# Layer 0: the copy of the transposed adjacency sums from PSUM into the weighted-row wall moves from the vector engine to the scalar engine

A Trainium2 kernel in raw Bass, reviewed for correctness before it was run.

## The reference

~~~python
import numpy as np
import jax
import jax.numpy as jnp
def _softmax(x, axis=-1):
    return jax.nn.softmax(x, axis=axis)
def _gelu(x):
    return jax.nn.gelu(x, approximate=True)
def _silu(x):
    return jax.nn.silu(x)
def _sigmoid(x):
    return jax.nn.sigmoid(x)
def _layernorm(x, axis=-1, eps=1e-05):
    m = jnp.mean(x, axis=axis, keepdims=True)
    v = jnp.var(x, axis=axis, keepdims=True)
    return (x - m) / jnp.sqrt(v + eps)
def _scatter_add(tgt, idx, src, axis=0):
    return tgt.at[idx].add(src)
def _segment_sum(src, seg, n):
    return jax.ops.segment_sum(src, seg, n)
kernel_name = 'mk_gnn_preln_d2_gnn_r8_0fe3b5'
def setup_inputs(seed: int=0):
    np.random.seed(seed)
    _w = jnp.asarray
    def _rec_inputs():
        import jax
        import jax.numpy as jnp
        _gk = jax.random.key(seed)
        x = -0.0005121 + 1.001 * jax.random.normal(jax.random.fold_in(_gk, 1), (6250, 64), jnp.float32)
        src = jax.random.randint(jax.random.fold_in(_gk, 2), (200000,), 0, 6250, jnp.int32)
        dst = jnp.minimum((6250 * jax.random.uniform(jax.random.fold_in(_gk, 3), (200000,)) ** 2.0).astype(jnp.int32), 49999)
        _o = jnp.argsort(dst, stable=True)
        src = src[_o]
        dst = dst[_o]
        edge_attr_64 = -2.25437e-05 + 0.999858 * jax.random.normal(jax.random.fold_in(_gk, 12), (200000, 64), jnp.float32)
        edge_weight = jax.random.uniform(jax.random.fold_in(_gk, 13), (200000,), jnp.float32, 0.0, 1)
        return (x, src, dst, edge_attr_64, edge_weight)
    x, src, dst, edge_attr_64, edge_weight = _rec_inputs()
    def _L0_gnn_setup():
        import jax, jax.numpy as jnp
        import numpy as np
        N_NODES = 6250
        N_EDGES = 100000
        D_IN = 64
        D_OUT = 64
        key = jax.random.key(seed)
        k_x, k_src, k_dst, k_w, k_b = jax.random.split(key, 5)
        x = jax.random.normal(k_x, (N_NODES, D_IN), dtype=jnp.float32)
        edge_src = jax.random.randint(k_src, (N_EDGES,), 0, N_NODES, dtype=jnp.int64)
        edge_dst = jax.random.randint(k_dst, (N_EDGES,), 0, N_NODES, dtype=jnp.int64)
        edge_w = jnp.ones((N_EDGES,), dtype=jnp.float32)
        W = jax.random.normal(k_w, (D_IN, D_OUT), dtype=jnp.float32) * (1.0 / np.sqrt(D_IN))
        b = jax.random.normal(k_b, (D_OUT,), dtype=jnp.float32) * 0.01
        return {'x': x, 'edge_src': edge_src, 'edge_dst': edge_dst, 'edge_w': edge_w, 'W': W, 'b': b}
    _L0_gnn_all = _L0_gnn_setup()
    _L0_gnn_in = {k: v for k, v in _L0_gnn_all.items() if k in ('W', 'b')}
    del _L0_gnn_all
    def _L1_gnn_setup():
        import jax, jax.numpy as jnp
        import numpy as np
        N_NODES = 12500
        N_EDGES = 125000
        D_NODE = 64
        D_EDGE = 64
        key = jax.random.key(seed)
        ks = jax.random.split(key, 8)
        node_features = jax.random.normal(ks[0], (N_NODES, D_NODE), dtype=jnp.float32)
        edge_features = jax.random.normal(ks[1], (N_EDGES, D_EDGE), dtype=jnp.float32)
        src = jax.random.randint(ks[2], (N_EDGES,), 0, N_NODES)
        tgt = jax.random.randint(ks[3], (N_EDGES,), 0, N_NODES)
        fan_msg = D_NODE + D_EDGE
        W_msg = jax.random.uniform(ks[4], (fan_msg, D_NODE), dtype=jnp.float32, minval=-1.0 / np.sqrt(fan_msg), maxval=1.0 / np.sqrt(fan_msg))
        b_msg = jnp.zeros((D_NODE,), dtype=jnp.float32)
        W_upd = jax.random.uniform(ks[5], (D_NODE, D_NODE), dtype=jnp.float32, minval=-1.0 / np.sqrt(D_NODE), maxval=1.0 / np.sqrt(D_NODE))
        b_upd = jnp.zeros((D_NODE,), dtype=jnp.float32)
        eps = jnp.zeros((1,), dtype=jnp.float32)
        return {'node_features': node_features, 'edge_features': edge_features, 'W_msg': W_msg, 'b_msg': b_msg, 'W_upd': W_upd, 'b_upd': b_upd, 'eps': eps, 'src': src, 'tgt': tgt}
    _L1_gnn_all = _L1_gnn_setup()
    _L1_gnn_in = {k: v for k, v in _L1_gnn_all.items() if k in ('W_msg', 'b_msg', 'W_upd', 'b_upd', 'eps')}
    del _L1_gnn_all
    return {'x': x, 'src': src, 'dst': dst, 'edge_attr_64': edge_attr_64, 'edge_weight': edge_weight, 'L0_gnn_W': _L0_gnn_in['W'], 'L0_gnn_b': _L0_gnn_in['b'], 'L1_gnn_W_msg': _L1_gnn_in['W_msg'], 'L1_gnn_b_msg': _L1_gnn_in['b_msg'], 'L1_gnn_W_upd': _L1_gnn_in['W_upd'], 'L1_gnn_b_upd': _L1_gnn_in['b_upd'], 'L1_gnn_eps': _L1_gnn_in['eps']}
def reference(x, src, dst, edge_attr_64, edge_weight, L0_gnn_W, L0_gnn_b, L1_gnn_W_msg, L1_gnn_b_msg, L1_gnn_W_upd, L1_gnn_b_upd, L1_gnn_eps):
    import jax
    import jax.numpy as jnp
    def _L0_gnn_ref(x, edge_src, edge_dst, edge_w, W, b):
        import jax, jax.numpy as jnp
        import numpy as np
        N_NODES = 6250
        N_EDGES = 100000
        D_IN = 64
        D_OUT = 64
        h = x @ W + b
        msgs = edge_w[:, None] * h[edge_src]
        agg = jax.ops.segment_sum(msgs, edge_dst, num_segments=N_NODES)
        deg = jax.ops.segment_sum(edge_w, edge_dst, num_segments=N_NODES)
        agg = agg / (deg[:, None] + 1e-06)
        return jax.nn.relu(agg)
    def _L1_gnn_ref(node_features, edge_features, W_msg, b_msg, W_upd, b_upd, eps, src, tgt):
        import jax, jax.numpy as jnp
        import numpy as np
        N_NODES = 12500
        N_EDGES = 125000
        D_NODE = 64
        D_EDGE = 64
        src_feats = node_features[src]
        msg_in = jnp.concatenate([src_feats, edge_features], axis=-1)
        messages = jax.nn.gelu(msg_in @ W_msg + b_msg)
        agg = jax.ops.segment_sum(messages, tgt, num_segments=node_features.shape[0])
        h = (1.0 + eps) * node_features + agg
        out = jax.nn.gelu(h @ W_upd + b_upd)
        return out
    h = jnp.maximum(_layernorm(x, axis=-1), 0.0)
    x = x + _L0_gnn_ref(h, src, dst, edge_weight, L0_gnn_W, L0_gnn_b)
    h = jnp.maximum(_layernorm(x, axis=-1), 0.0)
    x = x + _L1_gnn_ref(h, edge_attr_64, L1_gnn_W_msg, L1_gnn_b_msg, L1_gnn_W_upd, L1_gnn_b_upd, L1_gnn_eps, src, dst)
    return x
_drawn_inputs = setup_inputs
def setup_inputs(seed=0):
    import zlib
    import numpy as np
    out = dict(_drawn_inputs(seed))
    spreads = {'L1_gnn_b_msg': (0.0, 0.1), 'L1_gnn_b_upd': (0.0, 0.382)}
    factors = {'edge_weight': 3.58, 'L0_gnn_b': 8.0}
    for name, (base, spread) in spreads.items():
        noise = np.random.default_rng([zlib.crc32(name.encode()), seed]).standard_normal(out[name].shape)
        drawn = base * np.exp(spread * noise) if base else spread * noise
        out[name] = jnp.asarray(drawn.astype(out[name].dtype))
    for name, factor in factors.items():
        out[name] = (out[name] * factor).astype(out[name].dtype)
    return out
~~~

## The kernel before

This version passed the check below.

Parts that the change does not touch are left out, as marked.

~~~python
import concourse.bass as bass
from concourse import mybir
from contextlib import ExitStack
from dataclasses import dataclass
@dataclass(frozen=True)
class Zone:
    index: int
    first: int
    end: int
    JA: int
    WT: int
    WP: int
    tiles_before: int
    gathers_before: int
    slots: int
    J: int
    KH: int
    KW: int
    @property
    def JH(self):
        return self.J - self.JA
    @property
# ... lines 23 to 27 left out
    @property
    def group_cols(self):
        return self.JA * self.WT
    @property
# ... lines 32 to 38 left out
    def gathered(self, b):
        return b * self.JH + (self.gathers_before - self.first * self.JH)
    def gathered_half(self, h):
        return h * self.JH + (self.gathers_before // 2 - self.first // 2 * self.JH)
def two_layer_gnn(
    nc: bass.Bass,
# ... lines 45 to 57 left out
):
# ... lines 59 to 65 left out
    ALU = mybir.AluOpType
    ACT = mybir.ActivationFunctionType
    AX = mybir.AxisListType
    N, D = x.shape
    E = src.shape[0]
    P = 128
    NB = -(-N // P)
    FULL = N // P
    TAIL = N - FULL * P
    KB = 7
    UNITS = NB // KB
    assert UNITS * KB == NB and FULL == NB - 1 and TAIL > 0
    KD = KB * D
    J = 8
    G = P * J
    SLOTS = 4
    NG = -(-E // G)
    NG = -(-NG // SLOTS) * SLOTS
    BODIES = NG // SLOTS
    LAST = NG - 1
    assert (NG - 1) * G < E <= NG * G
    TWICE = NG * G - E
    assert TWICE % J == 0
    WIN = 72
    MAXW = -(-N // WIN)
    DA = D + 1
    HALF = (P, NG - P)
    ROWS2 = (HALF[1] - 1) // 16 * 16
    LN_EPS = 1e-5
    DEG_EPS = 1e-6
    KH = 2
    KW = -(-NB // KH)
    BANKS1 = 4
    ZONES, STRETCHES = [], []
    for bodies, ja, wt, wp, kh in ((8, 5, 3, 1, 1), (8, 5, 4, 1, 1), (8, 5, 6, 1, 2), (8, 4, 8, 1, 2),
                                   (BODIES - 32, 4, 10, 2, 2)):
        before = ZONES[-1] if ZONES else None
        ZONES.append(Zone(len(ZONES), before.end if before else 0, (before.end if before else 0) + bodies, ja, wt, wp,
                          before.tile(before.end) if before else 0, before.gathered(before.end) if before else 0,
                          SLOTS, J, kh, -(-NB // kh)))
    assert ZONES[-1].end == BODIES
    SET = J // 2
    assert all(z.JH <= SET and z.first % 2 == 0 and z.gathers_before % 2 == 0 for z in ZONES)
    JA = max(z.JA for z in ZONES)
    JH = max(z.JH for z in ZONES)
    RING = max(z.ring for z in ZONES)
    TILES = max(z.tiles for z in ZONES)
    COLS = max(z.cols for z in ZONES)
    GCOLS = max(z.group_cols for z in ZONES)
    RCOLS = max(z.ring * z.KW * z.WT for z in ZONES)
    HCOLS = max(z.ring * (z.KH * P + z.KW * z.WT) for z in ZONES)
    SCOLS = max(z.KH * P + z.WP * z.KW * z.WT for z in ZONES)
    assert all(z.KH * z.KW * z.WT <= 512 and z.KW * z.WT <= KH * P and z.KH in (1, KH) and z.tiles % BANKS1 == 0 and z.cols <= 512 and z.group_cols <= P
               and z.first * SLOTS % 32 == 0 for z in ZONES) and KH * P <= 256 and JA * P <= TWICE
    def zone_of(b):
        return next((z for z in ZONES if z.first <= b < z.end), None)
    for b in range(BODIES):
        zones = tuple(zone_of(b + i) for i in range(3))
        if STRETCHES and STRETCHES[-1][2] == zones:
            STRETCHES[-1][1] = b + 1
        else:
            STRETCHES.append([b, b + 1, zones])
    KA = KB
    NA = UNITS
    SPAN = KA * P
    PICKS = 2
    J0 = J - PICKS
    GATHERED = ZONES[-1].gathered_half((BODIES + 1) // 2)
    BANKS = (3, 5)
    SPLIT = 2
    ROUND_STEPS = 10 + TILES
    h0_table = nc.dram_tensor("h0_table", (N, D), fp32, kind="Internal").ap()
    p1_table = nc.dram_tensor("p1_table", (N, D), fp32, kind="Internal").ap()
    keys = nc.dram_tensor("keys", (KB, NG, PICKS * P), i16, kind="Internal").ap()
    least = nc.dram_tensor("least", (JA, NG), fp32, kind="Internal").ap()
    QB = (KB + 1) // 2
    BANK = 512
    assert QB * P == BANK and KB * DA <= BANK
    CONSTS = 7
    ctx = ExitStack()
    with ctx:
        def sb(name, shape, dt=fp32):
            return ctx.enter_context(nc.sbuf_tensor(name, shape, dt))
        def sem(name):
            return ctx.enter_context(nc.semaphore(name))
# ... lines 151 to 163 left out
        with nc.sbuf_tensor("adj", [P, KH * KW, COLS], fp32) as adj:
            for z in ZONES:
                kind = fp32 if z.WP == 1 else f32r
                with nc.sbuf_tensor(f"hot_p{z.index}", [P, z.ring, z.KH * P], kind) as hot_p[z.index], \
                        nc.sbuf_tensor(f"hot_c{z.index}", [P, z.ring, z.KW * z.WT], kind) as hot_hi[z.index]:
# ... lines 169 to 203 left out
        with nc.sbuf_tensor("src_raw", [P, 2, G], i32) as src_raw, nc.sbuf_tensor("dst_raw", [P, 2, G], i32) as dst_raw:
            pass
        for z in ZONES:
            if z.WP == 2:
                with nc.sbuf_tensor(f"hot_lo{z.index}", [P, z.ring, z.KW * z.WT], f32r) as hot_lo[z.index]:
                    pass
        hot_rest = sb("hot_rest", [P, RCOLS])
        for z in ZONES:
            kind = fp32 if z.WP == 1 else f32r
            with nc.sbuf_tensor(f"slow_p{z.index}", [P, z.KH * P], kind) as slow_p[z.index], \
                    nc.sbuf_tensor(f"slow_hi{z.index}", [P, z.KW * z.WT], kind) as slow_hi[z.index]:
                if z.WP == 2:
                    with nc.sbuf_tensor(f"slow_lo{z.index}", [P, z.KW * z.WT], kind) as slow_lo[z.index]:
# ... lines 217 to 265 left out
        dw = sb("dw", [P, SLOTS, 2, J + 1])
        onehot = sb("onehot", [P, SLOTS * (JH + 1) * WIN])
        hots1 = [onehot[:, i * (JH + 1) * WIN:(i + 1) * (JH + 1) * WIN].rearrange("p (j w) -> p j w", w=WIN)
                 for i in range(SLOTS)]
        spare = h_sb[:, :, :].rearrange("p n d -> p (n d)")
# ... lines 271 to 273 left out
        msgs += [spare[:, 2 * J * WIN + i * J * D:2 * J * WIN + (i + 1) * J * D] for i in range(2)]
        wall = room[:, 0:SLOTS * (JH + 1) * DA].rearrange("p (s j f) -> p s j f", s=SLOTS, j=JH + 1)
        wrows = [wall[:, s, :, :] for s in range(SLOTS)]
        tick = sb("tick", [1, SLOTS])
        ps = ctx.enter_context(nc.psum_tensor("ps", [P, 8, 512], fp32))
# ... lines 279 to 290 left out
        psX = ps[:, 5, :]
        psY = ps[:, 6, 0:SLOTS * DA].rearrange("p (s f) -> p s f", f=DA)
        s_w = sem("weights_loaded")
        s_x = [sem(f"x_loaded{u}") for u in range(UNITS)]
# ... lines 295 to 351 left out
        s_wdm = sem("tile_targets_compared")
        s_sum = sem("adjacency_sums_transposed")
        s_sumc = sem("adjacency_rows_ready")
        s_sv = sem("round_step")
        s_st = sem("round_tile_onehots_ready")
# ... lines 357 to 391 left out
        def _(sp):
            for one in (s_prow, s_sumTc, s_sumc):
                sp.sem_inc(one, 1)
            for one in s_used:
# ... lines 396 to 472 left out
            def load_ea(g, s):
                at = E - G if isinstance(g, int) and g == LAST else g * G
                v = edge_attr[bass.ds(at, G), :].rearrange("(j p) d -> p j d", j=J)
                sp.dma_start(ea[:, s, :].rearrange("p (j d) -> p j d", j=J), v).then_inc(s_ea[s], 16)
# ... lines 477 to 501 left out
        def _(pool):
# ... lines 503 to 517 left out
            for layer, table in ((0, h0_table), (1, p1_table)):
# ... lines 519 to 534 left out
                def half_gathers(z, b, p):
                    gathers(b + 1, b + 1, range(p * SET, p * SET + z.JH), p)
                if layer == 0:
                    for z in ZONES:
# ... lines 539 to 548 left out
        def _(act):
            def copy_dw(layer, g, slot, z=None):
                if layer == 0:
                    nc.scalar.copy(dw[:, slot, 1, 0:z.JH].unsqueeze(2), w_tab[:, z.JA:J, bass.ds(g, 1)])
                    nc.scalar.copy(dw[:, slot, 0, 0:z.JH + 1].unsqueeze(2),
                                   dst_tab[:, z.JA:J + 1, bass.ds(g, 1)]).then_inc(s_dw[layer], 1)
                else:
                    nc.scalar.copy(dw[:, slot, 0, 0:J].unsqueeze(2),
                                   dst_tab[:, 0:J, bass.ds(g, 1)]).then_inc(s_dw[layer], 1)
            def copy_scal(g, s):
                nc.scalar.copy(scal[:, s, :, :], adj_tab[:, bass.ds(g, 1), :, :].rearrange(
                    "p g q j -> p (g q) j")).then_inc(s_scal, 1)
            def copy_idx(g, s):
                nc.scalar.copy(idx[:, s, :].unsqueeze(2), src_tab[:, :, bass.ds(g, 1)]).then_inc(s_idx[s], 1)
            def copy_half_idx(z, b, p, s):
                nc.scalar.copy(idx[:, s, p * SET:p * SET + z.JH].unsqueeze(2),
                               src_tab[:, z.JA:J, bass.ds(b * SLOTS + s, 1)]).then_inc(s_idx[s], 1)
            def square(layer, u):
# ... lines 567 to 575 left out
            def high(u):
                nc.scalar.copy(parts[:, 0, :, u, :], unit(h_sb, u)).then_inc(s_hi, 1)
            def take(first, to, done):
                for half in range(2):
                    r = HALF[half]
                    act.wait_ge(s_tr, first + half + 1)
                    for m in range(2):
                        last = nc.scalar.copy(
                            to[:, 4 * m:4 * m + 4, half * P:half * P + r],
                            psR[half][:, m, :].rearrange("p (j g) -> p j g", g=P)[:, :, 0:r])
                    last.then_inc(done, 1)
            for u in range(UNITS + 1):
                if u < UNITS:
                    square(0, u)
                if u:
                    root(0, u - 1)
            take(0, src_tab, s_srct)
            act.wait_ge(s_srct, 2)
            for p in range(2):
                for s in range(SLOTS):
                    copy_half_idx(ZONES[0], p, p, s)
            for half in range(2):
                r = HALF[half]
                act.wait_ge(s_key, half + 1)
                for k in range(KB):
                    last = nc.scalar.activation(src_last[0:r, half, k, :, :], key[0:r, half, :, :], ACT.Copy,
                                                bias=-float(k * P))
                last.then_inc(s_last, 1)
            take(2, dst_tab, s_dwt)
            take(4, w_tab, s_dwt)
            act.wait_ge(s_dwt, 4)
            act.wait_ge(s_scan, 1)
            nc.scalar.copy(w_hi, w_tab[:, 0:JA, :]).then_inc(s_whi, 1)
            act.wait_ge(s_tables, 1)
            for s in range(3):
                copy_scal(s, s)
            for s in range(2):
                copy_dw(0, s, s, ZONES[0])
            def copy_block(z, b, t):
                act.wait_ge(s_block, z.tile(b) + (t + 1 + RING))
                nc.scalar.copy(adj[:, 0:z.KH * z.KW, t * z.WT:(t + 1) * z.WT],
                               psA[t % BANKS1][:, 0:z.KH * z.KW * z.WT].rearrange(
                    "p (k w) -> p k w", w=z.WT)).then_inc(s_adj, 1)
            def copy_blocks(z, b, s, more):
                for j in range(z.JA):
                    copy_block(z, b, s * z.JA + j)
                if more:
                    act.wait_ge(s_tile, z.tile(b) + s * z.JA)
                    copy_scal(b * SLOTS + (s + 3), (s + 3) % SLOTS)
            def copy_sums(z, b):
                act.wait_ge(s_sumT, b + 1)
                nc.scalar.copy(xs[:, 0:z.cols], psX[:, 0:z.cols]).then_inc(s_sumTc, 1)
            def hot(layer, b, s):
                act.wait_ge(s_dw[layer], b * SLOTS + (s + 1))
                act.wait_ge(s_done, b * SLOTS + (layer * NG + s + 1))
                for j in range(J):
                    last = nc.scalar.activation(hots[s][:, j, :], iota[:, :], ACT.Abs, scale=-1.0,
                                                bias=dw[:, s, 0, j:j + 1])
                last.then_inc(s_dist[layer], 1)
                act.wait_ge(s_dist[layer], b * SLOTS + (s + 1))
                nc.scalar.activation(hots[s], hots[s], ACT.Relu, scale=-1.0,
                                     bias=1.0).then_inc(s_oh[layer], 1)
            for s in range(SLOTS):
                copy_blocks(ZONES[0], 0, s, True)
            def weigh(z, b, h, p, s, ahead, further):
                act.wait_ge(s_gat[p][s], z.gathered_half(h) * 16 + 16 * z.JH)
                if further:
                    copy_half_idx(further, b + 2, p, s)
                elif not ahead:
                    copy_idx(s, s)
                act.wait_ge(s_dw[0], b * SLOTS + (s + 1))
                act.wait_ge(s_done, b * SLOTS + (s + 1))
                for j in range(z.JH):
                    last = nc.scalar.activation(wrows[s][:, j, :], rows[:, s, p * SET + j, :], ACT.Copy,
                                                scale=dw[:, s, 1, j:j + 1])
                last.then_inc(s_used[s], 1)
            def next_dw(z, b, s):
                act.wait_ge(s_done, b * SLOTS + (s + 1))
                copy_dw(0, b * SLOTS + s, s % SLOTS, z)
            def first(b, h, p, here, ahead, further):
                for s in range(2):
                    weigh(here, b, h, p, s, ahead, further)
                for s in range(2, SLOTS):
                    next_dw(here, b, s)
                copy_sums(here, b)
                if ahead:
                    copy_blocks(ahead, b + 1, 0, True)
                    copy_blocks(ahead, b + 1, 1, further)
                for s in range(2, SLOTS):
                    weigh(here, b, h, p, s, ahead, further)
                    if ahead:
                        copy_blocks(ahead, b + 1, s, further)
                for s in range(2):
                    if ahead:
                        next_dw(ahead, b, SLOTS + s)
                    else:
                        act.wait_ge(s_done, NG + s + 1)
                        copy_dw(1, s, s)
            act.wait_ge(s_rows, len(ZONES) - 1)
            for start, end, zones in STRETCHES:
                if end - start > 1:
                    with act.Fori(start // 2, end // 2) as h:
                        for p in range(2):
                            first(2 * h + p, h, p, *zones)
                if (end - start) % 2:
                    first(end - 1, (end - 1) // 2, (end - 1) % 2, *zones)
            act.wait_ge(s_scale, 1)
            def copy_hT(v):
                act.wait_ge(s_ht, v + 1)
                if v >= 2:
                    act.wait_ge(s_tab, v - 1)
                    act.wait_ge(s_seed, v - 1)
                nc.scalar.copy(hT[:, v % 2, 0:QB - 1, :], psH[v % 2][:, 0:QB - 1, :])
                nc.scalar.copy(hT[0:D, v % 2, QB - 1, :], psH[v % 2][0:D, QB - 1, :]).then_inc(s_htc, 1)
            def seed(v):
                act.wait_ge(s_htc, v + 1)
                nc.scalar.activation(nodes(v)[:, 0:KB:2, :], hT[0:D, v % 2, :, :], ACT.Copy,
                                     scale=scale1[0:D, 0:1])
                nc.scalar.activation(nodes(v)[:, 1:KB:2, :], hT[D:P, v % 2, 0:QB - 1, :], ACT.Copy,
                                     scale=scale1[D:P, 0:1]).then_inc(s_seed, 1)
            def high_of(u):
                act.wait_ge(s_tabc, u + 1)
                high(u)
            for u in range(UNITS):
                if u >= 3:
                    copy_hT(u - 3)
                if u >= UNITS - 2:
                    high_of(u - (UNITS - 2))
                square(1, u)
                if u:
                    root(1, u - 1)
                if u >= 3:
                    seed(u - 3)
# ... lines 709 to 719 left out
            def message(b, s):
                act.wait_ge(s_et, b * SLOTS + (s + 1))
                nc.scalar.copy(eT[:, :], psT[:, :]).then_inc(s_etc, 1)
                hot(1, b, s)
                act.wait_ge(s_used[s], b + (1 + BODIES + 2))
# ... lines 725 to 742 left out
        def _(pe):
# ... lines 744 to 774 left out
            def picks(b, q):
# ... lines 776 to 781 left out
                for t in range(PICKS):
                    to = ps[:, BANKS[q % 2] + t, 0:NA * D]
                    for k in range(KA):
                        for part in range(SPLIT):
                            last = nc.tensor.matmul(to, hot[:, k, t * P:(t + 1) * P],
                                                    parts[:, part, k, :, :].rearrange("p a d -> p (a d)"),
                                                    start=(k == 0 and part == 0),
                                                    stop=(k == KA - 1 and part == SPLIT - 1))
                last.then_inc(s_picked, 1)
            def block_product(z, to, one, two):
# ... lines 792 to 796 left out
            def blocks_of(z, b, s):
                for j in range(z.JA):
                    t = s * z.JA + j
                    pe.wait_ge(s_tile, z.tile(b) + (t + 1))
                    pe.wait_ge(s_adj, z.tile(b) + (t + 1))
                    block_product(z, psA[t % BANKS1], hot_p[z.index][:, t % z.ring, :], hot_c(z, t % z.ring)).then_inc(
                        s_block, 1)
            def adjacency_sums(z, b):
                pe.wait_ge(s_adj, z.tile(b) + (z.tiles + BANKS1))
# ... lines 806 to 811 left out
            def sums_back(z, b):
                pe.wait_ge(s_sumTc, b + 2)
                pe.wait_ge(s_wd, b + 1)
                pe.wait_ge(s_sumc, b + 1)
                n = z.group_cols
                for s in range(SLOTS):
                    nc.tensor.matmul(psY[0:n, s, 0:D], xs[:, s * n:(s + 1) * n], eye2[:, :], start=True, stop=True)
                    last = nc.tensor.matmul(psY[0:n, s, D:DA], wd[z.index][:, 1, s, :, :].rearrange("p j w -> p (j w)"),
                                            ones_col[:, :], start=True, stop=True)
                last.then_inc(s_sum, 1)
            def further_rounds(z, b):
                with pe.If((more_flags(b) & (1 << SLOTS)) > 0):
# ... lines 824 to 838 left out
            def product(layer, s, lhs, width, sets, done, z=None):
                n = J if layer else z.JH + 1
                hot = hots[s] if layer else hots1[s]
                for j in range(n):
# ... lines 843 to 861 left out
            IDLE = 192
# ... lines 863 to 869 left out
            def all_rounds():
                with pe.If(pe.value_load(row_any[0:1, 0:1], min_val=0, max_val=1) > 0):
                    pe.wait_ge(s_sumTc, BODIES + 1)
                    for z in ZONES:
                        with pe.Fori(z.first, z.end) as b:
                            further_rounds(z, b)
            def first(b, here, ahead, further):
                more = more_flags(b)
                if not ahead:
                    all_rounds()
                if ahead:
                    blocks_of(ahead, b + 1, 0)
                sums_back(here, b)
                for s in range(1, SLOTS, 2):
                    if s > 1 and ahead:
                        blocks_of(ahead, b + 1, s - 1)
                    if ahead:
                        blocks_of(ahead, b + 1, s)
                    if s == 1:
                        pe.wait_ge(s_sumc, b + 2)
                    for r in (s - 1, s):
                        if not ahead and r == SLOTS - 1:
                            busy(28)
                        pe.wait_ge(s_used[r], b + 3)
                        window(0, b, r, lambda j, r=r: wrows[r][:, j, :], DA, 1, here)
                    for r in (s - 1, s):
                        more_windows(0, b, r, lambda j, r=r: wrows[r][:, j, :], DA, 1, more, here)
                if ahead:
                    adjacency_sums(ahead, b + 1)
            for start, end, zones in STRETCHES:
                if end - start > 1:
# ... lines 901 to 962 left out
            def second(b, last_body):
                for s in range(SLOTS):
                    if not (last_body and s == SLOTS - 1):
                        edge_transpose(b, s, 1)
                        picks(b, s + 1)
                    last_group = last_body and s == SLOTS - 1
                    if last_group:
                        pe.wait_ge(s_prow, NG)
# ... lines 971 to 993 left out
        def _(dve):
# ... lines 995 to 1138 left out
            def row_targets(z):
                n = z.group_cols
                return nc.vector.scalar_tensor_tensor(out=dst_tab[0:n, J, z.groups], in0=lo_rows[0:n, z.groups],
                                                      scalar=place[0:n, z.index:z.index + 1],
# ... lines 1143 to 1170 left out
            for z in ZONES:
# ... lines 1172 to 1176 left out
                else:
                    meta(nc.vector.memset(adj_tab[:, z.groups, 3, :], 0.0))
            nc.vector.memset(wall, 0.0).then_inc(s_tables, 1)
            def onehots(layer, slot, done, z=None):
                to, n = (hots[slot], J) if layer else (hots1[slot][:, 0:z.JH + 1, :], z.JH + 1)
                nc.vector.tensor_tensor(to, iota[:, :].unsqueeze(1).to_broadcast([P, n, WIN]),
                                        dw[:, slot, 0, 0:n].unsqueeze(2).to_broadcast([P, n, WIN]),
# ... lines 1184 to 1189 left out
            def tile_onehots(z, one, two, number, done):
                nc.vector.tensor_scalar(one, iota_p[:, 0:z.KH * P], number(0), None, ALU.is_equal)
                tile_columns(z, two, number).then_inc(done, 1)
            def build(z, b, s):
                dve.wait_ge(s_scal, b * SLOTS + (s + 1))
                if z.KH == 1:
                    build_group(z, b, s)
                    return
                for j in range(z.JA):
                    t = s * z.JA + j
                    if not (isinstance(b, int) and b == z.first):
                        dve.wait_ge(s_block, z.tile(b) + (t + 1 + RING - z.ring))
                    elif t == 0:
                        dve.wait_ge(s_block, z.tiles_before + RING)
                    elif t >= z.ring:
                        dve.wait_ge(s_block, z.tiles_before + (t + 1 + RING - z.ring))
                    tile_onehots(z, hot_p[z.index][:, t % z.ring, :], hot_c(z, t % z.ring),
                                 lambda q, j=j, s=s: scal[:, s, q, j:j + 1], s_tile)
            def build_group(z, b, s):
                t = s * z.JA
                if not (isinstance(b, int) and b == z.first):
                    dve.wait_ge(s_block, z.tile(b) + (t + z.JA + RING - z.ring))
                elif s == 0:
                    dve.wait_ge(s_block, z.tiles_before + RING)
                elif s >= 2:
                    dve.wait_ge(s_block, z.tiles_before + (t + z.JA + RING - z.ring))
                shape = [P, z.JA, P]
                nc.vector.tensor_tensor(hot_p[z.index][:, t % z.ring:t % z.ring + z.JA, :],
                                        iota_p[:, 0:P].unsqueeze(1).to_broadcast(shape),
                                        scal[:, s, 0, 0:z.JA].unsqueeze(2).to_broadcast(shape), ALU.is_equal)
                for j in range(z.JA):
                    tile_columns(z, hot_c(z, (t + j) % z.ring),
                                 lambda q, j=j: scal[:, s, q, j:j + 1]).then_inc(s_tile, 1)
            def by_target(z, to, rel, w, compared, level, done):
                shape = [P, SLOTS, z.JA, z.WT]
                nc.vector.tensor_tensor(to[:, 0, :, :, :], rel.unsqueeze(3).to_broadcast(shape),
                                        iota[:, 0:z.WT].unsqueeze(1).unsqueeze(1).to_broadcast(shape),
                                        ALU.is_equal).then_inc(compared, 1)
                dve.wait_ge(compared, level)
                nc.vector.tensor_tensor(to[:, 1, :, :, :], to[:, 0, :, :, :],
                                        w.unsqueeze(3).to_broadcast(shape), ALU.mult).then_inc(done, 1)
            def of_body(z, tab, b):
                return tab[:, 0:z.JA, bass.ds(b * SLOTS, SLOTS)].rearrange("p j s -> p s j")
            def tile_weights(z, b):
                by_target(z, wd[z.index], of_body(z, rel_tab, b), of_body(z, w_tab, b), s_wdm, b + 1, s_wd)
            def rows_of_sums(z, b):
                dve.wait_ge(s_sum, b + 1)
                n = z.group_cols
                nc.vector.tensor_copy(wall[0:n, :, z.JH, :], psY[0:n, :, :]).then_inc(s_sumc, 1)
            def make_pick(b, q):
                dve.wait_ge(s_bc[q % 2], (b * (SLOTS // 2) + (q // 2 + 1)) * 16)
                nc.vector.tensor_scalar(pick_all[:, q % 2, :].rearrange("p (k e) -> p k e", k=KA),
                                        src_bc[:, q % 2, :, 0:PICKS * P], node_f[:, 0:1], None,
                                        ALU.is_equal).then_inc(s_pick, 1)
            def next_pick(b, q):
                dve.wait_ge(s_picked, b * SLOTS + (q - 1))
                make_pick(b, q)
            def picked_rows(b, q):
                g = b * SLOTS + q
                bank = BANKS[q % 2]
                dve.wait_ge(s_picked, g + 1)
                dve.wait_ge(s_used[q % SLOTS], b + (BODIES + q // SLOTS + 2))
                dve.wait_ge(s_prow, g + 1)
                of = mask[:, bass.ds(g, 1), :, :].rearrange("p g t a -> p (g t) a")
                nc.vector.tensor_tensor(sel[:, :, :, :],
                                        ps[:, bank:bank + PICKS, 0:NA * D].rearrange("p t (a d) -> p t a d", d=D),
                                        of.unsqueeze(3).to_broadcast([P, PICKS, NA, D]), ALU.mult).then_inc(s_sel, 1)
                dve.wait_ge(s_sel, g + 1)
                nc.vector.tensor_reduce(rows[:, q % SLOTS, J0:J, 0:D],
                                        sel[:, :, :, :].rearrange("p t a d -> p t d a"),
                                        AX.X, ALU.add).then_inc(s_prow, 1)
            def more_flags(b):
                return dve.value_load(row_i[0:1, bass.ds(b * SLOTS, 1), 3], min_val=0, max_val=2 ** (SLOTS + 1) - 1)
            def base_of(b, s):
                return dve.value_load(row_i[0:1, bass.ds(b * SLOTS + s, 1), 0], min_val=0, max_val=N - 1)
            def sums(layer, b, s, width, base, more, z=None):
                g = b * SLOTS + s
                par = s % 2
                dve.wait_ge(s_win[layer], b * SLOTS + (s + 1))
                dve.wait_ge(s_acc[layer], b * SLOTS + (s + 2))
                to = sums_sb[0:width, bass.ds(base, WIN)]
                nc.vector.tensor_tensor(to, to, psW[par][0:width, :], ALU.add).then_inc(s_acc[layer], 1)
                with dve.If((more & (1 << s)) > 0):
                    count = dve.value_load(row_i[0:1, bass.ds(g, 1), 1], min_val=1, max_val=MAXW)
                    before = dve.value_load(row_i[0:1, bass.ds(g, 1), 2], min_val=0, max_val=MAXW * NG)
                    dve.wait_ge(s_acc[layer], b * SLOTS + (s + 3))
                    dve.sem_inc(s_passed, 1)
                    with dve.Fori(0, count - 1) as i:
                        k = before + i + 1
                        n = J if layer else z.JH + 1
                        nc.vector.tensor_scalar_add(dw[:, s, 0, 0:n], dw[:, s, 0, 0:n],
                                                    -float(WIN)).then_inc(s_more_dw[layer], 1)
                        dve.wait_ge(s_more_dw[layer], k)
                        onehots(layer, s, s_more_oh[layer], z)
# ... lines 1284 to 1338 left out
                            one(nc.vector.tensor_tensor(to, to, psX[0:DA, t * z.WT:(t + 1) * z.WT], ALU.add),
                                1 + TILES - z.tiles if t == z.tiles - 1 else 1)
                        assert steps[0] == ROUND_STEPS
            for s in range(2):
                build(ZONES[0], 0, s)
            spans = high_i[:, 0:PICKS, :]
            spans_f = dst_f[:, 0, 0:PICKS * NG].rearrange("p (j g) -> p j g", j=PICKS)
            def mask_spans():
                meta(nc.vector.tensor_copy(spans, src_tab[:, J0:J, :]))
                highest(spans, spans)
                meta(nc.vector.tensor_copy(spans_f, spans))
            def mask_table():
                nc.vector.tensor_tensor(mask[:, :, :, :].rearrange("p g t a -> p t g a"),
                                        spans_f.unsqueeze(3).to_broadcast([P, PICKS, NG, NA]),
                                        iota[:, 0:NA].unsqueeze(1).unsqueeze(1).to_broadcast([P, PICKS, NG, NA]),
                                        ALU.is_equal).then_inc(s_mask, 1)
                dve.wait_ge(s_mask, 1)
            dve.wait_ge(s_srct, 2)
            dve.wait_ge(s_rowsr, 16 * sum(z.JA for z in ZONES[1:]))
            for z in ZONES[1:]:
                row_targets(z).then_inc(s_rows, 1)
            dve.wait_ge(s_zero, 1)
            tile_weights(ZONES[0], 0)
            for s in range(2, SLOTS):
                build(zone_of(0), 0, s)
            for s in range(2):
                build(zone_of(1), 1, s)
            def first(b, here, ahead, further):
                if not ahead:
                    all_rounds()
                for s in range(SLOTS):
                    if s % 2 == 0:
                        for r in (s, s + 1):
                            dve.wait_ge(s_dw[0], b * SLOTS + (r + 1))
                            onehots(0, r, s_oh[0], here)
                        if s == 0:
                            more = more_flags(b)
                        base0 = base_of(b, s)
                    if s < 2 and ahead:
                        build(ahead, b + 1, s + 2)
                    if s >= 2 and further:
                        build(further, b + 2, s - 2)
                    if s >= 2 and not ahead:
                        dve.wait_ge(s_sumT, BODIES)
                        make_pick(0, s - 2)
                    if s == 0:
                        rows_of_sums(here, b)
                        if ahead:
                            tile_weights(ahead, b + 1)
                    if s % 2:
                        base1 = base_of(b, s)
                        sums(0, b, s - 1, DA, base0, more, here)
                        sums(0, b, s, DA, base1, more, here)
            for start, end, zones in STRETCHES:
                if end - start > 1:
                    with dve.Fori(start, end) as b:
                        first(b, *zones)
                else:
                    first(start, *zones)
                if end == ZONES[3].end - 1:
                    mask_spans()
                if end == ZONES[3].end:
                    mask_table()
            def residual(u):
                dve.wait_ge(s_agg, u + 1)
                agg = psU[u % 2].rearrange("p (n f) -> p n f", f=DA)
                step(nc.vector.tensor_scalar_add(deg[:, 0, :], agg[:, :, D], DEG_EPS))
                step(nc.vector.reciprocal(deg[:, 1, :], deg[:, 0, :]))
                step(nc.vector.tensor_tensor(unit(h_sb, u), agg[:, :, 0:D],
                                             deg[:, 1, :].unsqueeze(2).to_broadcast([P, KB, D]), ALU.mult))
                nc.vector.scalar_tensor_tensor(out=unit(x_sb, u), in0=unit(h_sb, u), scalar=0.0, in1=unit(x_sb, u),
                                               op0=ALU.max, op1=ALU.add).then_inc(s_x1, 1)
                dve.wait_ge(s_x1, u + 1)
            def table_rows(u):
                dve.wait_ge(s_tab, u + 1)
                nc.vector.tensor_tensor(unit(h_sb, u), psP[u % 2].rearrange("p (n d) -> p n d", d=D),
                                        bm_bc[:, :].unsqueeze(1).to_broadcast([P, KB, D]), ALU.add).then_inc(s_tabc, 1)
            dve.wait_ge(s_w, 16 * 11)
            nc.vector.tensor_scalar_add(scale1[:, :], eps_sb[:, :], 1.0).then_inc(s_scale, 1)
            dve.wait_ge(s_scale, 1)
            for u in range(UNITS + 4):
                if u < UNITS:
                    residual(u)
                    centre(1, u)
                if 2 <= u < UNITS + 2:
                    normed(1, u - 2)
                if 1 <= u <= UNITS:
                    variance(1, u - 1)
                if u >= 4:
                    table_rows(u - 4)
                if u >= UNITS + 2:
                    low(u - (UNITS + 2))
            for u in range(2, UNITS):
                low(u)
# ... lines 1433 to 1447 left out
            def second(b, last_body):
                for s in range(SLOTS):
# ... lines 1450 to 1455 left out
                    else:
                        odd = base_of(b, s)
                    if not (last_body and s == SLOTS - 1):
                        picked_rows(b, s + 1)
                        message_sum(b, s, 1)
# ... lines 1461 to 1476 left out
_INS = ["x", "src", "dst", "edge_attr_64", "edge_weight", "L0_gnn_W", "L0_gnn_b", "L1_gnn_W_msg",
        "L1_gnn_b_msg", "L1_gnn_W_upd", "L1_gnn_b_upd", "L1_gnn_eps"]
_OUTS = [((6250, 64), "float32")]
def kernel(**inputs):
# ... lines 1481 to 1486 left out
    for name in _INS:
        a = _np.ascontiguousarray(inputs[name])
        arrays[f"in_{name}_dram"] = a
        args.append(nc.dram_tensor(f"in_{name}_dram", a.shape, _mybir.dt.from_np(a.dtype), kind="ExternalInput").ap())
    for i, (shape, dtype) in enumerate(_OUTS):
        dt = _mybir.dt.from_np(_np.dtype(dtype))
        args.append(nc.dram_tensor(f"out_{i}_dram", shape, dt, kind="ExternalOutput").ap())
# ... lines 1494 to 1498 left out
~~~

## The change

In layer 0, each body's tile sums come back through PSUM (`psY`) and are stored as the extra row `z.JH` of `wall`, where the window matmuls pick them up. The change takes this copy off the vector engine, which also builds the one-hots, tile weights and window sums, and gives it to the scalar engine. There it runs between the first and second group of block copies, when the tensor engine should have produced the sums. The semaphores `s_sum` and `s_sumc` keep their counts, and only the engine that waits and increments changes.

~~~diff
--- before.py
+++ after.py
@@ -621,8 +621,12 @@
                     copy_block(z, b, s * z.JA + j)
                 if more:
                     act.wait_ge(s_tile, z.tile(b) + s * z.JA)
                     copy_scal(b * SLOTS + (s + 3), (s + 3) % SLOTS)
+            def rows_of_sums(z, b):
+                act.wait_ge(s_sum, b + 1)
+                n = z.group_cols
+                nc.scalar.copy(wall[0:n, :, z.JH, :], psY[0:n, :, :]).then_inc(s_sumc, 1)
             def copy_sums(z, b):
                 act.wait_ge(s_sumT, b + 1)
                 nc.scalar.copy(xs[:, 0:z.cols], psX[:, 0:z.cols]).then_inc(s_sumTc, 1)
             def hot(layer, b, s):
@@ -659,8 +663,10 @@
                     next_dw(here, b, s)
                 copy_sums(here, b)
                 if ahead:
                     copy_blocks(ahead, b + 1, 0, True)
+                rows_of_sums(here, b)
+                if ahead:
                     copy_blocks(ahead, b + 1, 1, further)
                 for s in range(2, SLOTS):
                     weigh(here, b, h, p, s, ahead, further)
                     if ahead:
@@ -1231,12 +1237,8 @@
             def of_body(z, tab, b):
                 return tab[:, 0:z.JA, bass.ds(b * SLOTS, SLOTS)].rearrange("p j s -> p s j")
             def tile_weights(z, b):
                 by_target(z, wd[z.index], of_body(z, rel_tab, b), of_body(z, w_tab, b), s_wdm, b + 1, s_wd)
-            def rows_of_sums(z, b):
-                dve.wait_ge(s_sum, b + 1)
-                n = z.group_cols
-                nc.vector.tensor_copy(wall[0:n, :, z.JH, :], psY[0:n, :, :]).then_inc(s_sumc, 1)
             def make_pick(b, q):
                 dve.wait_ge(s_bc[q % 2], (b * (SLOTS // 2) + (q // 2 + 1)) * 16)
                 nc.vector.tensor_scalar(pick_all[:, q % 2, :].rearrange("p (k e) -> p k e", k=KA),
                                         src_bc[:, q % 2, :, 0:PICKS * P], node_f[:, 0:1], None,
@@ -1380,12 +1382,10 @@
                         build(further, b + 2, s - 2)
                     if s >= 2 and not ahead:
                         dve.wait_ge(s_sumT, BODIES)
                         make_pick(0, s - 2)
-                    if s == 0:
-                        rows_of_sums(here, b)
-                        if ahead:
-                            tile_weights(ahead, b + 1)
+                    if s == 0 and ahead:
+                        tile_weights(ahead, b + 1)
                     if s % 2:
                         base1 = base_of(b, s)
                         sums(0, b, s - 1, DA, base0, more, here)
                         sums(0, b, s, DA, base1, more, here)
~~~

## The check

The check is the build for the chip, then a run in the instruction-level simulator with its race detector on. The run must end, and the outputs must be finite and agree with the reference within bounds. The ways it can end:

A. it passes
B. a data race: two accesses to the same memory (SBUF, PSUM or DRAM) that nothing orders, a PSUM bank conflict among them
C. a semaphore race: a wait that different increments can meet, or an increment or clear that is not ordered with a wait and can change what the wait sees
D. deadlock or hang: instructions wait on each other for ever, whether the build finds the cycle, the simulator stops, or the run times out
E. NaN or inf turns up in an output or on the way
F. wrong values: finite, but they differ from the reference by more than the check allows
G. a read of memory that was never written or still holds another tile's data, or an access out of bounds
H. the build refuses the kernel: no space, an operand or instruction that the hardware rules do not allow, or a check of the builder such as low-precision accumulation
I. the chip stops the program with an error

## The review, before the run

**Deadlock on the new ACT order.**
- ACT in `first(b)` now runs `copy_sums(b)`, `copy_blocks(b+1, 0)`, `rows_of_sums(b)`, then `copy_blocks(b+1, 1)`.
- PE runs `blocks_of(b+1, 0)`, `sums_back(b)`, `blocks_of(b+1, 1)`, then `pe.wait_ge(s_sumc, b + 2)`.
- `sums_back(b)` needs `s_sumTc` at b+2, which `copy_sums(b)` gives on top of SP's priming increment. It also needs `s_wd` at b+1 and `s_sumc` at b+1, which come from earlier work.
- PE's second block group can need `s_adj` from ACT copies issued after `rows_of_sums(b)`, and that only needs `sums_back(b)`. There is no cycle.

**`s_sumc` counts.** SP primes it with one increment and each body adds one, now from ACT. The waits b+1 and b+2 still match.

**`psY` (bank 6).** PE writes it after `pe.wait_ge(s_sumc, b + 1)`, and ACT reads it after `act.wait_ge(s_sum, b + 1)`. Both directions are ordered.

**`wall` row `z.JH`.**
- The previous reader is PE's windows of body b-1. Before the copy, ACT has waited on `s_done` for slots 0 and 1 in `weigh` and for slots 2 and 3 in `next_dw`, so all four are covered.
- The next readers wait for `s_sumc` at b+2.
- The initial memset is ordered by `s_tables`, on which ACT waits.

**Shape and numerics.** It is the same fp32 copy with the same partitions `0:n`, and ACT may read PSUM. This is safe.

**What the removed DVE wait also protected: `wd`.** This is the place that deserves the least trust.
- `tile_weights(ahead, b + 1)` calls `by_target`, which writes `to[:, 0]` and `to[:, 1]` of `wd[z.index]`. There is one such buffer per zone. Its index 0/1 separates the comparison from the weighted result, not bodies.
- PE reads `wd[z.index][:, 1, s, :, :]` for body b in `sums_back(b)`.
- Before the change, DVE ran `rows_of_sums(here, b)` directly before `tile_weights(ahead, b + 1)`. Its `dve.wait_ge(s_sum, b + 1)` meant PE had finished reading `wd`. `by_target` itself waits only on its own `s_wdm`.

**Other waits that could order it.** DVE's remaining waits in `first(b)` before `tile_weights` are these:
- `s_dw[0]` at b*4+2. ACT raised it at the end of body b-1, after windows of b-1.
- `s_scal` at (b+1)*4+3. It comes from `copy_blocks(b, 3)` in body b-1.
- `s_block`, in `build(ahead, b+1, 2)`. Zone 0 has KH=1 and JA=5. `build_group` lets s=0 and s=1 of the first body fill different slots with no wait between them, so the ring holds at least 10 tiles.
  - With ring 10 and t=10, the wait is `z.tile(b+1) + 10 + 5 + RING - 10`, which is five blocks of body b+1.
  - Those five are exactly `blocks_of(b+1, 0)`, which PE issues before `sums_back(b)`. A larger ring waits for less.

The `s_win` waits in `sums` come after `tile_weights` in DVE's program. Nothing therefore orders PE's read of `wd` for body b before DVE's write for body b+1.

**Trip b=0.** PE's `sums_back(0)` waits for `s_sumTc` at 2, behind ACT's two `weigh` calls (row gathers) and `copy_sums`. DVE needs only blocks 0 to 4 of body 1, which PE issues before `sums_back(0)`, and nothing keeps it from overwriting `wd[0]` before PE has read it. PE's `s_wd >= 1` stays true when DVE raises it to 2, so that wait does not stop PE from reading body 1's weights. The degree column would then be wrong too, but the unordered write and read should be reported first.

The repair is a `dve.wait_ge(s_sum, b + 1)` before `tile_weights(ahead, b + 1)`, or a second `wd` buffer with its own wait.

Chances: A 4%, B 86%, C 2%, D 2%, E 0.5%, F 4%, G 0.5%, H 0.5%, I 0.5%.

Forecast: B

## The result

The version failed with a data race.

~~~text
RaceCondition: Single-core race (core 0)
WRITE(wd) without proper synchronization with prior op READ(wd) which is PE instruction #131, but this WRITE is only synchronized with PE instructions through #129.
Prior Instruction I-5329 :  PE Matmult out=[dt.float32@ps_set+3136:[[4096, 15], [1, 1]]] in=[dt.float32@ones_col_set:[[1, 128], [1, 1]], dt.float32@wd_set+160:[[320, 128], [1, 15]]] start_tensor_calc=True stop_tensor_calc=True tile_size=(128, 32) tile_position=(0, 0) 
Current Instruction I-13798 : DVE TensorTensor out=[dt.float32@wd_set+160:[[320, 128], [1, 60]]] in=[dt.float32@wd_set:[[320, 128], [1, 60]], dt.float32@w_tab_set:R[DVE_tmp_13801][[1568, 128], [1, 4], [196, 5], [0, 3]]] op=AluOpType.mult  update:S[tile_weights_by_target]++1
~~~

## The repair

A later version passed the same check. Against the failing version:

~~~diff
--- before.py
+++ after.py
@@ -1378,18 +1378,19 @@
                         base0 = base_of(b, s)
                     if s < 2 and ahead:
                         build(ahead, b + 1, s + 2)
                     if s >= 2 and further:
                         build(further, b + 2, s - 2)
                     if s >= 2 and not ahead:
                         dve.wait_ge(s_sumT, BODIES)
                         make_pick(0, s - 2)
                     if s == 0 and ahead:
+                        dve.wait_ge(s_sum, b + 1)
                         tile_weights(ahead, b + 1)
                     if s % 2:
                         base1 = base_of(b, s)
                         sums(0, b, s - 1, DA, base0, more, here)
                         sums(0, b, s, DA, base1, more, here)
             for start, end, zones in STRETCHES:
                 if end - start > 1:
                     with dve.Fori(start, end) as b:
                         first(b, *zones)
~~~

## Why

The fault is a lost ordering on `wd`. Before the change, DVE ran these calls back to back in slot 0 of each body:

~~~python
rows_of_sums(here, b)
if ahead:
    tile_weights(ahead, b + 1)
~~~

The removed copy began with `dve.wait_ge(s_sum, b + 1)`. PE raises `s_sum` on the last matmul of `sums_back(b)`, the function that reads `wd[z.index][:, 1, s, :, :]`. That one wait therefore did two jobs. It protected the read of `psY`, and it held the next overwrite of `wd` until PE had finished with the old weights.

Moving the function to ACT took the wait along. What stayed was `if s == 0 and ahead:` followed by `tile_weights(ahead, b + 1)`. `by_target` waits only on its own `compared` semaphore, which DVE itself raises. PE's `pe.wait_ge(s_wd, b + 1)` covers write before read, not read before the next write.

The message fits this step by step.
- **The read.** It outputs to `ps_set+3136`. Bank 6 starts at 6 × 512 = 3072 and the offset is 64 = D, so this is `psY[0:n, 0, D:DA]`, the degree matmul of slot 0 in `sums_back`. Its 15 columns are JA × WT = 5 × 3, which is zone 0.
- **The write.** It is the `ALU.mult` half of `by_target`, with 60 = 4 × 5 × 3 columns, also zone 0. Its table offset sits in a register, so it comes from a loop trip and not from the static call `tile_weights(ZONES[0], 0)`. The `is_equal` half goes to `wd_set+0`, which this matmul does not read, so it is not the write named.
- **The numbers.** DVE is synchronized with PE through #129 and the read is #131. In `sums_back`, the slot-0 matmul into `0:D` comes just before the one into `D:DA`. That fits #130 and #131, with #129 as the last matmul of `blocks_of(ahead, b + 1, 0)`. That would be the block DVE waits for in `build(ahead, b + 1, 2)`: five blocks of body b+1, if zone 0's ring is 10.

The repair adds one line, `dve.wait_ge(s_sum, b + 1)`, ahead of `tile_weights(ahead, b + 1)`. The increment sits on the last matmul of `sums_back(b)`, after all four slots' reads of `wd`. Both DVE writes come after the wait, so the read and the overwrite are truly ordered. This is a cure and does not merely quiet the check.

It adds no cycle. In code order, `sums_back(b)` needs `s_wd` at b+1, which the previous `tile_weights` gave before this wait.

The other lines in the repair's diff are context. The copy itself stays on ACT, and the repaired version passed. So its place in the ACT stream, its `s_sum` wait, the `s_sumc` counts and the ACT read of `psY` were not at fault.

Some points stay open. The trip in which the checker stopped is not stated. The definitions of `wd`, of the ring and of `block_product` are left out, so mapping #129 to the last block matmul is a fit and not a proof. The run stopped at the race, so it does not show whether the values would have come out wrong.

## On a chip

It could do harm: if DVE's multiply reaches `wd` before PE has read it, `psY[..., D:DA]` takes weights of the next body, and the layer-0 degrees used in `residual` are wrong. This rests on the code and on the Trainium skill's architecture overview, which says that engines run in parallel and that unsynchronized access to the same memory is a real hazard; whether the timing loses on a chip was not run.

## The review in hindsight

The review was right in both cause and letter. The deciding step was to ask "What the removed DVE wait also protected: `wd`" and then to list the waits that the printed code leaves on DVE in `first(b)` before `tile_weights`. It showed that the closest one, `s_block`, reaches only "`blocks_of(b+1, 0)`, which PE issues before `sums_back(b)`". The tool's gap between #129 and #131 fits that boundary, and the proposed `dve.wait_ge(s_sum, b + 1)` is the line the later version added.

One detail is doubtful: "There is one such buffer per zone." The message gives `wd_set` a row of 320 elements and puts half 1 at 160, although zone 0 needs only 2 × 4 × 5 × 3 = 120. The size 320 = 2 × 4 × 4 × 10 is that of the last zone, so the zones seem to share one tensor. The declaration is left out above and the conclusion does not depend on it. Sharing would mean that the wait matters at zone changes as well.

## What to carry to other kernels

When an operation moves to another engine, its waits leave the old engine's stream too. List what the old engine does after the removed wait, and for each buffer it overwrites there, find another wait that covers every earlier reader. A semaphore that says data is ready does not stop the producer from overwriting that data for the next trip. Compare the furthest instruction of the reading engine that the remaining waits reach with the position of the read itself.
